# A change to a kernel

A Trainium2 kernel in raw Bass. Each change is traced through the code before it is run; then its result is given, and at the end why.

## The inputs

The reference program's inputs, by name, type and shape:

~~~text
x: float32 [2, 1024, 256]
ctx_1024: float32 [2, 154, 256]
g_xattn: float32 [4]
g_ffn: float32 [4]
L0_xattn_Wq: float32 [256, 256]
L0_xattn_Wk: float32 [256, 256]
L0_xattn_Wv: float32 [256, 256]
L0_xattn_gru_wih: float32 [768, 256]
L0_xattn_gru_whh: float32 [768, 256]
L0_xattn_gru_bih: float32 [768]
L0_xattn_gru_bhh: float32 [768]
L0_xattn_slot_norm_w: float32 [256]
L0_xattn_input_norm_w: float32 [256]
L0_ffn_packed_weight: int32 [16384]
L0_ffn_weight_scale: float32 [1]
L0_ffn_bias: float32 [256]
L1_xattn_wq: float32 [256, 256]
L1_xattn_bq: float32 [256]
L1_xattn_wk: float32 [256, 256]
L1_xattn_bk: float32 [256]
L1_xattn_wv: float32 [256, 256]
L1_xattn_bv: float32 [256]
L1_xattn_wo: float32 [256, 256]
L1_xattn_bo: float32 [256]
L1_ffn_weight: float32 [256, 256]
L1_ffn_aux_weight1: float32 [256, 256]
L1_ffn_aux_weight2: float32 [256, 256]
L1_ffn_bias: float32 [256]
L2_xattn_Wq: float32 [256, 256]
L2_xattn_bq: float32 [256]
L2_xattn_Wk: float32 [256, 256]
L2_xattn_bk: float32 [256]
L2_xattn_Wv: float32 [256, 256]
L2_xattn_bv: float32 [256]
L2_xattn_Wo: float32 [256, 256]
L2_xattn_bo: float32 [256]
L2_ffn_Wr: float32 [8, 256]
L2_ffn_br: float32 [8]
L2_ffn_W1: float32 [8, 1024, 256]
L2_ffn_b1: float32 [8, 1024]
L2_ffn_W2: float32 [8, 256, 1024]
L2_ffn_b2: float32 [8, 256]
L3_xattn_Wq: float32 [256, 256]
L3_xattn_bq: float32 [256]
L3_xattn_Wk: float32 [256, 256]
L3_xattn_bk: float32 [256]
L3_xattn_Wv: float32 [256, 256]
L3_xattn_bv: float32 [256]
L3_ffn_router_w: float32 [32, 256]
L3_ffn_router_bias: float32 [32]
L3_ffn_gate_w: float32 [32, 128, 256]
L3_ffn_up_w: float32 [32, 128, 256]
L3_ffn_down_w: float32 [32, 256, 128]
L3_ffn_sgate_w: float32 [512, 256]
L3_ffn_sup_w: float32 [512, 256]
L3_ffn_sdown_w: float32 [256, 512]
~~~

## The kernel

This version passes the check below. Parts that the changes do not touch are left out, as marked.

~~~python
import itertools
from contextlib import ExitStack
import concourse.bass as bass
from concourse import mybir
F32 = mybir.dt.float32
BF16 = mybir.dt.bfloat16
I32 = mybir.dt.int32
U32 = mybir.dt.uint32
ALU = mybir.AluOpType
ACT = mybir.ActivationFunctionType
AX = mybir.AxisListType
P = 128
B, S, D, M = 2, 1024, 256, 154
C = D // P
T = B * S // P
GT = 4
GN = GT * P
G = T // GT
GB = G // B
# ... lines 20 to 29 left out
SPARE = E4 * REGION
EX = 12
DX = D + EX
# ... lines 33 to 40 left out
class Chain:
    def __init__(self, eng, sem, per_turn=0, turn=0):
        self.eng, self.sem, self.n = eng, sem, 0
        self.base, self.per_turn = turn * per_turn, per_turn
    def step(self, ins):
        ins.then_inc(self.sem, 1)
        self.n += 1
    def settle(self, n=None):
        self.eng.wait_ge(self.sem, self.base + (self.n if n is None else n))
    def close(self):
        assert self.n == self.per_turn, (self.n, self.per_turn)
class Series:
    def __init__(self, sem, totals):
        self.sem, self.base, n = sem, {}, 0
# ... lines 55 to 57 left out
    def at(self, stage, n):
        return self.sem, self.base[stage] + n
# ... lines 60 to 64 left out
    def at(self, stage, n):
        return self.series[stage % 2].at(stage, n)
def weight(ap):
    return ap.rearrange("(c p) n -> p c n", p=P)
def build(nc, d, out, last_stage):
    ctx = ExitStack()
    with ctx:
        def sb(name, shape, dt=F32):
            return ctx.enter_context(nc.sbuf_tensor(name, shape, dt))
        def sem(name):
            return ctx.enter_context(nc.semaphore(name))
        def series(name, totals):
            return Series(sem(name), totals)
        psum = ctx.enter_context(nc.psum_tensor("psum", [P, 8, 512], F32))
        bank = [psum[:, i] for i in range(8)]
        x_tok = sb("x_tok", [P, T, D])
        ident = sb("ident", [P, P])
        ones = sb("ones", [P, P])
        ctxT = sb("ctxT", [P, C, BM])
        tanh_g = sb("tanh_g", [P, 8])
# ... lines 85 to 92 left out
        xn = sb("xn", [P, G, GT, DX])
# ... lines 94 to 97 left out
        add_row = sb("add_row", [P, 5, D])
# ... lines 99 to 105 left out
        hT = carve(C * T * P).rearrange("p (c n) -> p c n", c=C)
        read_once = used[0]
        wqkv0 = carve(3 * C * D).rearrange("p (w c n) -> p w c n", w=3, c=C)
        wih = carve(C * 3 * D).rearrange("p (c n) -> p c n", c=C)
        read_once_end = used[0]
        whh = carve(C * 3 * D).rearrange("p (c n) -> p c n", c=C)
        vec0 = carve(16 * C).rearrange("p (v c) -> p v c", c=C)
        squares_at = used[0]
        sq = carve(2 * C * GN).rearrange("p (q c n) -> p q c n", q=2, c=C)
# ... lines 115 to 193 left out
        wtri = side[:, 0:3 * C * D].rearrange("p (w c n) -> p w c n", w=3, c=C)
        wtri12 = side[:, 1536:2560].rearrange("p (w c n) -> p w c n", w=2, c=C)
# ... lines 196 to 243 left out
        before = sb("before", [P, P], BF16)
# ... lines 245 to 383 left out
                ring[op] = len(emptied_by)
                emptied_by.append("vector" if op[0] in ("untangle", "project", "tri") else "scalar")
# ... lines 386 to 393 stand in the diff
        rows_loaded = sem("rows_loaded")
        w3_loaded = sem("w3_loaded")
        wmha_loaded = [sem(f"wmha_loaded{l}") for l in range(2)]
        rows_ready = sem("rows_ready")
# ... lines 398 to 402 left out
        tri_folded = sem("tri_folded")
        tri_copied = sem("tri_copied")
# ... lines 405 to 410 left out
        ring_emptied = {k: sem(f"ring_emptied_{k}") for k in ("scalar", "vector")}
        most_done, most_found = sem("most_done"), sem("most_found")
# ... lines 413 to 419 stand in the diff
        expert5_loaded = sem("expert5_loaded")
        w1_tile = [sem(f"w1_tile{u}") for u in range(2)]
# ... lines 422 to 455 left out
        gains_ready = sem("gains_ready")
# ... lines 457 to 459 left out
        xnT_ready = series("xnT_ready", {0: G * C, 1: G, 5: G * C, 6: 2 * G * C})
        late_turns = {turn: i for i, turn in enumerate(((6, 0), (6, 1), (6, 2), (7, 0), (6, 3), (7, 1), (7, 2), (7, 3)))}
        h_ready = sem("h_ready")
# ... lines 463 to 466 left out
        context_copied = series("context_copied", {"gained": C, "kq": C, "vw": 4})
        sq_ready = sem("sq_ready")
        ms_ready = sem("ms_ready")
# ... lines 470 to 480 left out
        gate_done = {k: sem(f"gate_{k}_done") for k in ("hn", "r", "z", "xn")}
        gate_read = {k: sem(f"gate_{k}_read") for k in ("hn", "r", "z", "xn")}
# ... lines 483 to 508 left out
        def turn_late(pe, s, g):
            i, b = late_turns[s, g], late_bank(s, g)
            pe.wait_ge(*xn_ready.at(s, g + 1))
            for c in range(C):
                if b == 0 and i:
                    pe.wait_ge(*xnT_ready.at(6, (i - 1) * C + c + 1))
# ... lines 515 to 517 left out
        def copy_late(act, s, g):
            i, b = late_turns[s, g], late_bank(s, g)
            for c in range(C):
                act.wait_ge(*turned.at(6, i * C + c + 1))
                act.activation(place(s, g)[:, c], bank[b + c][:], ACT.Copy).then_inc(xnT_ready.sem, 1)
        logit_bank, rank_bank = bank[4][:, 0:GT * E4], bank[5][:, 0:GT * E4]
        def logits_tensor(pe, g):
            pe.wait_ge(wr7_loaded, 2 * 16)
            pe.wait_ge(*xnT_ready.at(6, (late_turns[7, g] + 1) * C))
# ... lines 527 to 553 left out
        def hot_vector(dve, ch, g):
# ... lines 555 to 557 left out
                dve.memset(r["earlier"][:, 0], 0.0).then_inc(earlier_ready.sem, 1)
            dve.wait_ge(*logits_done.at(7, g + 1))
            dve.tensor_tensor(r["logits"], logit_bank.rearrange("p (t e) -> p t e", t=GT),
                              br7.unsqueeze(1).broadcast_to([P, GT, E4]), ALU.add).then_inc(logits_read.sem, 1)
# ... lines 562 to 587 left out
                dve.tensor_tensor(r["earlier"][:, n + 1], r["earlier"][:, n], r["any_hot"][:, t],
                                  ALU.add).then_inc(earlier_ready.sem, 1)
# ... lines 590 to 614 left out
        def tiles_vector(dve, ch):
# ... lines 616 to 625 left out
            dve.tensor_scalar(r["tiles_b"][0:E4], ones[0:E4], r["count"][0:E4, 0:1], None, ALU.mult).then_inc(tiles_ready.sem, 1)
# ... lines 627 to 648 left out
        def route_tensor(pe, s, wr, wr_loaded, free):
# ... lines 650 to 654 left out
            for g in range(G):
                turn_group(pe, s, g)
                pe.wait_ge(*xnT_ready.at(s, (g + 1) * C))
# ... lines 658 to 672 left out
            pe.matmul(bank[5][0:E, 0:1], r["earlier"][:, T], ones_bf[:, 0:1], start=True, stop=True).then_inc(count_done.sem, 1)
# ... lines 674 to 685 left out
        def route_vector(dve, ch, s, br):
# ... lines 687 to 689 left out
            for g in range(G):
                ts_ = slice(g * GT, (g + 1) * GT)
                dve.wait_ge(*logits_done.at(s, g + 1))
                dve.tensor_tensor(r["logits"][:, ts_], bank[2 + g % 2][:, 0:GT * E].rearrange("p (t e) -> p t e", t=GT),
                                  br.unsqueeze(1).broadcast_to([P, GT, E]), ALU.add).then_inc(logits_read.sem, 1)
# ... lines 695 to 716 left out
                        ins = dve.tensor_tensor(r["earlier"][:, n + 1], r["earlier"][:, n], r["any_hot"][:, n], ALU.add)
                    else:
                        ins = dve.tensor_copy(r["earlier"][:, 1], r["any_hot"][:, 0])
# ... lines 720 to 727 left out
            dve.tensor_scalar(r["tiles_b"][0:E], ones[0:E], r["count"][0:E, 0:1], None, ALU.mult).then_inc(tiles_ready.sem, 1)
# ... lines 729 to 751 left out
        def scatter_gpsimd(pool):
# ... lines 753 to 755 left out
            for n in range(T):
                pool.indirect_dma_start(xs5, bass.IndirectOffsetOnAxis(route[5]["slot_i"][:, n, 0:1].bitcast(U32), 0),
                                        xn[:, n // GT, n % GT, 0:D5], None).then_inc(scattered.sem, 16)
        def scatter7_gpsimd(pool, g):
            pool.wait_ge(*slots_ready.at(7, g + 1))
            for t in range(GT):
                n = g * GT + t
                for k in range(K4):
                    pool.indirect_dma_start(xs7, bass.IndirectOffsetOnAxis(r7["slot_i"][:, n, k:k + 1].bitcast(U32), 0),
                                            xn[:, g, t], None).then_inc(scattered.sem, 16)
# ... lines 766 to 831 left out
        def quads_sync(sp):
            def load(q, v):
                for t in range(4):
                    row = sp.value_load(first_row[0:1, bass.ds(4 * q + t, 1)], min_val=0, max_val=SPARE * P)
# ... lines 836 to 995 left out
        def last_group_vector(dve, ch):
            first = 4 * (G - 1)
# ... lines 998 to 1161 left out
        def single_context_tensor(pe):
# ... lines 1163 to 1166 left out
            pe.transpose(bank[0][0:3, 0:P], max6[:, 0:3], ident[:]).then_inc(max_turned, 1)
            pe.wait_ge(max_diag, 1)
            pe.matmul(bank[1][:, 0:3], ones[0:3], max6[0:3, 4:7], start=True, stop=True).then_inc(max_spread, 1)
# ... lines 1170 to 1201 left out
        def single_context_vector(dve, ch):
# ... lines 1203 to 1214 left out
            dve.tensor_scalar(max6[0:3, 4:7], ident[0:3, 0:3], max6[0:3, 3:4], None, ALU.mult).then_inc(max_diag, 1)
# ... lines 1216 to 1234 left out
        def single_tensor(pe):
            def scores(g):
                b = g // GB
                turn_late(pe, 6, g)
                pe.wait_ge(*xnT_ready.at(6, (late_turns[6, g] + 1) * C))
# ... lines 1240 to 1300 left out
        def single_scalar(act):
# ... lines 1302 to 1307 left out
            for g in range(G):
# ... lines 1309 to 1323 left out
                act.activation(probs6T[:, u], bank[4], ACT.Copy).then_inc(main_copied6, 1)
# ... lines 1325 to 1334 left out
        def single_vector(dve, ch):
# ... lines 1336 to 1376 left out
            norm = iter(())
            for g in range(G):
# ... lines 1379 to 1392 left out
                norm = next_norm_parts(dve, ch, 6, g)
# ... lines 1394 to 1425 left out
        def layer_norm_parts(dve, ch, s, g):
            u = g % 2
            for t in range(GT):
                ch.step(dve.bn_stats(stats[:, u, t], x_tok[:, g * GT + t]))
                k = ch.n
                yield True
            ch.settle(k)
            for t in range(GT):
                ch.step(dve.bn_aggr(meanvar[:, u, t], stats[:, u, t]))
            k = ch.n
            yield True
            ch.settle(k)
            v, y, t_ = (nwt[:, u, k, 0:GT] for k in range(3))
            ch.step(dve.tensor_scalar(v, meanvar[:, u, :, 1], LN_EPS, None, ALU.add))
            k = ch.n
            yield
            ch.settle(k)
            yield from rsqrt_newton(ch, v, y, t_)
            if s in ln_ready:
                dve.scalar_tensor_tensor(shift_ln[:, g], meanvar[:, u, :, 0], -1.0, y, ALU.mult, ALU.mult)
                dve.tensor_copy(scale_ln[:, g], y).then_inc(ln_ready[s], 1)
                yield
                return
            for t in range(GT):
                ins = dve.tensor_scalar(xn[:, g, t, 0:D], x_tok[:, g * GT + t], meanvar[:, u, t, 0:1],
                                        nwt[:, u, 1, t:t + 1], ALU.subtract, ALU.mult)
                if t == GT - 1:
                    ins.then_inc(xn_ready.of(s), 1)
                k = ch.n
                yield True
        def together(*works):
            works = list(works)
            while works:
                works = [w for w in works if next(w, works) is not works]
        def run(parts, between=()):
            between = iter(between)
# ... lines 1462 to 1479 stand in the diff
                ins = act.activation(xn[:, g, t, 0:D], x_tok[:, g * GT + t], ACT.Identity, bias=shift_ln[:, g, t:t + 1],
                                     scale=scale_ln[:, g, t:t + 1])
            ins.then_inc(xn_ready.of(s), 1)
        def gain(s):
            k = (4 if s % 2 else 0) + s // 2
            return tanh_g[:, k:k + 1]
        last_turn = ITERS - 1
# ... lines 1487 to 1505 stand in the diff
                    pool.wait_ge(sinv_ready, it * B + b + 1)
                    if b == 0:
                        pool.wait_ge(h_ready, it * 8 + 8)
                    pool.tensor_tensor(vWs[:, b], vW[:, b], sinv[:, 0, b:b + 1].broadcast_to([P, 3 * D]), ALU.mult)
                    pool.tensor_tensor(vWsr[0:MS, b], vWr[0:MS, b], sinv[0:MS, 1, b:b + 1].broadcast_to([MS, D]),
                                       ALU.mult).then_inc(vws_ready, 1)
                if it is not last_turn:
                    for q in range(G - 1):
                        squares(it + 1, q)
# ... lines 1515 to 1543 left out
        def mha_rows_gpsimd(pool, l):
            row = add_row[:, 1 + l]
            pool.wait_ge(rows_ready, 2)
# ... lines 1547 to 1550 left out
            pool.tensor_tensor(row, row, crow[:, l], ALU.add).then_inc(rows_summed, 1)
            pool.wait_ge(rows_summed, l + 1)
            pool.tensor_tensor(row, row, gain(2 + 2 * l).broadcast_to([P, D]), ALU.mult).then_inc(cvec_ready.sem, 1)
# ... lines 1554 to 1589 left out
        def add_row_gpsimd(pool, s, k, g):
            pool.wait_ge(*xn_ready.at(s, g + 1))
            xs = x_tok[:, g * GT:(g + 1) * GT]
            pool.tensor_tensor(xs, xs, add_row[:, k].unsqueeze(1).broadcast_to([P, GT, D]), ALU.add).then_inc(row_added.sem, 1)
        def context_slots_tensor(pe):
            pe.wait_ge(c_sq, 1)
# ... lines 1596 to 1602 stand in the diff
                    for c in range(C):
                        ins = pe.matmul(bank[2 + 2 * w + o][:, 0:BM], wqkv0[:, 1 + w, c, o * P:(o + 1) * P],
                                        PnT[:, c], start=(c == 0), stop=(c == C - 1))
                    ins.then_inc(context_summed.sem, 1)
# ... lines 1607 to 1612 stand in the diff
                                    start=(c == 0), stop=(c == C - 1))
                ins.then_inc(context_summed.sem, 1)
            pe.wait_ge(c_kv_copied, 4)
            half = 3 * D // 2
            for b in range(B):
                if b:
                    pe.wait_ge(*context_copied.at("vw", 1))
# ... lines 1620 to 1624 left out
                if b:
                    pe.wait_ge(*context_copied.at("vw", 2))
                for c in range(C):
                    for j in range(3):
                        ins = pe.matmul(bank[6][32 * j:32 * j + MR, 0:D], kvT[:, 1, c, b * M + P:(b + 1) * M],
# ... lines 1630 to 1655 stand in the diff
                    if q >= 2:
                        pe.wait_ge(spread_copied, it * 6 + q - 1)
                    pe.matmul(bank[(q + 1) % 2][:], ones[:], diag[:, q % 2], start=True, stop=True).then_inc(spread_ready, 1)
                for q in range(G):
                    pe.wait_ge(h_ready, it * 8 + 2 * q + 2)
                    if q == 1:
# ... lines 1662 to 1668 stand in the diff
                    elif q == 3:
                        for k in range(G):
# ... lines 1671 to 1673 left out
                    b = q // GB
                    for dst, keys0 in ((main, [kqT[:, c, b * M:b * M + P] for c in range(C)]),
                                       (rem[0:MS], [kqR[:, c, b].rearrange("p j m -> p (j m)") for c in range(C)])):
                        for c in range(C):
                            ins = pe.matmul(dst, keys0[c], hT[:, c, q * GN:(q + 1) * GN], start=(c == 0),
# ... lines 1679 to 1685 left out
                def recurrent_part(q, o, blocks=("hn", "r", "z")):
                    j = 2 * q + o
                    h = [hT[:, c, q * GN:(q + 1) * GN] for c in range(C)]
                    for k in blocks:
# ... lines 1690 to 1695 left out
                        ins = gate_block(k, cols, [whh[:, c] for c in range(C)], h, True, k == "hn")
                        if k == "hn":
                            ins.then_inc(gate_done["hn"], 1)
                def input_part(q, o):
                    j, b = 2 * q + o, q // GB
                    n0 = (q % GB) * GN
                    pe.wait_ge(attn_ready, it * G + q + 1)
                    if o == 0 and q % GB == 0:
# ... lines 1704 to 1709 stand in the diff
                                  e_rem[rows, b, n0:n0 + GN], start=(k == "xn"), stop=False,
                                  tile_position=(32 * gate, 0))
                    for gate, k in enumerate(("r", "z", "xn")):
                        cols = slice(gate * D + o * P, gate * D + (o + 1) * P)
                        gate_block(k, cols, [vWs[:, b]], [e_main[:, b, n0:n0 + GN]], False, True).then_inc(gate_done[k], 1)
                def row_sums(b):
# ... lines 1716 to 1718 left out
                    for i in range(GB):
                        q = b * GB + i
                        pe.matmul(bank[1][32 * q:32 * q + 32], sinv_rep[:, 0, b], e_main[:, b, i * GN:(i + 1) * GN],
# ... lines 1722 to 1744 left out
                for q in range(1, G):
# ... lines 1746 to 1748 left out
                    input_part(q, 0)
                    if it is last_turn:
# ... lines 1751 to 1757 stand in the diff
                    input_part(q, 1)
            with pe.Fori(0, ITERS - 1) as it:
                turn(it)
            turn(last_turn)
        def finish_slots_tensor(pe, q):
            pe.wait_ge(h_ready, 8 * ITERS + 2 * q + 2)
# ... lines 1764 to 1785 left out
        def tern_product_tensor(pe, g):
            if g == 0:
                pe.wait_ge(tern_ready, 4)
            pe.wait_ge(*xnT_ready.at(1, g + 1))
# ... lines 1790 to 1809 left out
        def mha_context_tensor(pe, part):
            if part == 0:
                pe.wait_ge(wmha_loaded[0], 6 * 16)
                pe.wait_ge(h_ready, 8 * ITERS + 8)
# ... lines 1814 to 1824 left out
        def mha_tensor(pe):
# ... lines 1826 to 1835 left out
            def turn(n, c):
                l, g = divmod(n, G)
                pe.wait_ge(*xn_ready.at(2 + 2 * l, g + 1))
                if n == 0:
                    pe.wait_ge(h_ready, 8 * ITERS + 8)
# ... lines 1841 to 1948 left out
            def tri(g, half):
                pe.wait_ge(*emptied(("tri_turn", g, C - 1)))
                dst = fill(("tri", g, half))
                for t in range(2):
                    for c in range(C):
                        n0 = (2 * half + t) * P
                        ins = pe.matmul(dst[:, t * D:(t + 1) * D], xnT[:, 1, c, n0:n0 + P], wtri12[:, 1, c],
                                        start=(c == 0), stop=(c == C - 1))
                ins.then_inc(ring_filled, 1)
            for op in flow():
# ... lines 1959 to 1964 left out
                elif op[0] == "product":
                    tern_product_tensor(pe, op[1])
# ... lines 1967 to 1988 stand in the diff
                act.wait_ge(*context_summed.at("kq", o + 1))
                if o == 0:
                    act.wait_ge(c_rms, 2)
                for b in range(B):
                    act.activation(kqR[:, o, b, :, 0:MR],
                                   bank[2 + o][:, b * M + P:(b + 1) * M].unsqueeze(1).broadcast_to([P, 3, MR]), ACT.Copy,
                                   scale=vec0[:, SLOTW, o:o + 1])
                act.activation(kqT[:, o], bank[2 + o][:, 0:BM], ACT.Copy, scale=vec0[:, SLOTW, o:o + 1]).then_inc(context_copied.sem, 1)
            half = 3 * D // 2
            for b in range(B):
                act.wait_ge(*context_summed.at("vw", b * 2 + 1))
                for h in range(2):
                    ins = act.activation(vW[:, b, h * half:(h + 1) * half], bank[4 + h][:, 0:half], ACT.Copy)
# ... lines 2002 to 2012 stand in the diff
                def copy_spread(q):
                    act.wait_ge(spread_ready, it * 8 + q + 1)
                    act.activation(spread[:, q], bank[(q + 1) % 2][:], ACT.Copy).then_inc(spread_copied, 1)
# ... lines 2016 to 2021 left out
                def gates(q, o):
                    j = 2 * q + o
                    for k, dst, bias, fn in (("hn", gate_u, 5, ACT.Identity), ("r", gate_r, 0, ACT.Tanh),
                                             ("z", gate_z, 1, ACT.Tanh)):
                        act.wait_ge(gate_done[k], it * 8 + j + 1)
                        if k == "hn" and j >= 2:
                            act.wait_ge(h_ready, 8 + it * 8 + j - 1)
                        act.activation(dst[:, o], bank[dict(hn=4, r=5, z=6)[k]][:], fn, bias=bsum[:, bias, o:o + 1],
                                       scale=0.5).then_inc(gate_read[k], 1)
                def candidate(q, o):
                    j = 2 * q + o
                    act.wait_ge(gate_read["xn"], it * 8 + 8 + j + 1)
                    act.activation(cand[:, o], cand[:, o], ACT.Tanh, bias=vec0[:, BIH + 2, o:o + 1]).then_inc(cand_ready, 1)
# ... lines 2035 to 2057 left out
        def tern_scalar(act, g):
# ... lines 2059 to 2061 left out
            act.activation(qT[:, g % 2].rearrange("p c n -> p (c n)"), bank[2].bitcast(BF16), ACT.Copy).then_inc(xnT_ready.sem, 1)
# ... lines 2063 to 2085 left out
        def mha_scalar(act):
# ... lines 2087 to 2091 left out
            def turn(n, c):
                src = filled(("turn", n, c))
                act.activation(xnT[:, 0, c], src, ACT.Copy).then_inc(ring_emptied["scalar"], 1)
# ... lines 2095 to 2098 left out
            def shift(n):
                src = filled(("shift", n))
                act.activation(negT[:, n % 2], src.bitcast(BF16)[:, 0:GN], ACT.Copy).then_inc(ring_emptied["scalar"], 1)
# ... lines 2102 to 2105 left out
            def values(n, r):
                src = filled(("values", n, r))
                act.activation(heads[:, r % 2], src, ACT.Copy).then_inc(ring_emptied["scalar"], 1)
            def back(n, c):
                src = filled(("back", n, c))
                act.activation(headsT[:, c], src, ACT.Copy).then_inc(ring_emptied["scalar"], 1)
            def tri_turn(g, c):
                src = filled(("tri_turn", g, c))
                act.activation(xnT[:, 1, c], src, ACT.Copy).then_inc(ring_emptied["scalar"], 1)
            def tanh(g):
                act.wait_ge(*emptied(("tri", g, 1)))
                act.activation(tri_out[:, g % 2], tri_out[:, g % 2], ACT.Tanh).then_inc(tri_tanh, 1)
            def normalise(s, g):
                normalise_scalar(act, s, g)
            for op in flow():
                if op[0] == "context":
                    mha_context_scalar(act, *op[1:])
                elif op[0] in ("norm1", "norm2"):
                    normalise_scalar(act, int(op[0][4]), op[1])
                elif op[0] == "tern_turn":
                    tern_scalar(act, op[1])
# ... lines 2127 to 2137 stand in the diff
            dve.tensor_scalar(bsum[:, 5], vec0[:, BHH + 2], 0.5, None, ALU.mult).then_inc(c_rms, 1)
            dve.wait_ge(*context_summed.at("squares", 1))
            v, y, t_ = (spread[:, k, 0:BM] for k in range(3))
            ch.step(dve.tensor_scalar(v, bank[6][:, 0:BM], 1.0 / D, RMS_EPS, ALU.mult, ALU.add))
# ... lines 2142 to 2148 stand in the diff
        def slot_iterations_vector(dve, main):
            steps = sem("slot_steps")
            def turn(it):
                ch = Chain(dve, steps, SLOT_STEPS, it)
                def diagonal(q, col, j):
                    if j >= 2:
                        dve.wait_ge(spread_ready, it * 8 + j - 1)
                    dve.tensor_tensor(diag[:, q % 2].rearrange("p (t n) -> p t n", t=GT),
                                      ident[:].unsqueeze(1).broadcast_to([P, GT, P]),
                                      col.unsqueeze(2).broadcast_to([P, GT, P]), ALU.mult).then_inc(diag_ready, 1)
                dve.wait_ge(ms_ready, it * G + G)
# ... lines 2160 to 2166 left out
                def scale_scores(q):
# ... lines 2168 to 2172 left out
                    for k, (src, dst, n) in enumerate(((main, e_main, P), (rem, e_rem, MS))):
                        dve.tensor_tensor_reduce(dst[0:n, b, n0:n0 + GN], src[0:n, :], spread[0:n, q], 1.0, -3.0e38,
                                                 ALU.mult, ALU.max, mx[0:n, k, b, q % GB:q % GB + 1]).then_inc(scores_scaled, 1)
# ... lines 2176 to 2206 left out
                def argument(q, o):
# ... lines 2208 to 2211 left out
                    dve.wait_ge(gate_done["xn"], it * 8 + j + 1)
                    dve.tensor_tensor(cand[:, o], bank[7][:], gate_u[:, o], ALU.add).then_inc(gate_read["xn"], 1)
                def new_slots(q, o):
# ... lines 2215 to 2218 left out
                    dve.wait_ge(gate_done["xn"], it * 8 + 2 * q + 2)
# ... lines 2220 to 2223 left out
                    dve.scalar_tensor_tensor(h, gate_r[:, o], 0.5, cand[:, o], ALU.mult, ALU.add).then_inc(h_ready, 1)
# ... lines 2225 to 2257 left out
                ch.close()
            with dve.Fori(0, ITERS - 1) as it:
# ... lines 2260 to 2266 stand in the diff
                dve.tensor_scalar(unpacked[:], packed[:], 2 * k, 3, ALU.arith_shift_right,
                                  ALU.bitwise_and).then_inc(unpacked_ready, 1)
                dve.wait_ge(unpacked_ready, k + 1)
                dve.tensor_scalar(tern[:, :, k * 64:(k + 1) * 64], unpacked[:], -1.0, None, ALU.add).then_inc(tern_ready, 1)
        def quantise(dve, ch, g):
            top, scale, back = (amax[:, g, k] for k in range(3))
            dve.wait_ge(*xn_ready.at(1, g + 1))
            ch.step(dve.tensor_reduce(top, xn[:, g, :, 0:D], AX.X, ALU.max, apply_absolute_value=True))
# ... lines 2275 to 2304 left out
        def finish_slots_vector(dve, ch, g):
            if g == 0:
                dve.wait_ge(gains_ready, 1)
# ... lines 2308 to 2354 left out
        def mha_vector(dve, ch):
            norms = {}
            early = {}
            def finish_early(name):
                while name in early:
                    first = next(iter(early))
                    for _ in early.pop(first):
                        pass
            def advance_early():
                pieces = 8
                while early and pieces > 0:
                    first = next(iter(early))
# ... lines 2367 to 2389 left out
            def project(n, half):
# ... lines 2391 to 2397 left out
                dve.scalar_tensor_tensor(xs, src, gain(s), xs, ALU.mult, ALU.add).then_inc(ring_emptied["vector"], 1)
                if half == 1:
                    dve.wait_ge(*emptied(("project", n, 1)))
                    dve.sem_inc(x_done.of(s), 1)
# ... lines 2402 to 2407 left out
            def settle(g):
                dve.wait_ge(tri_tanh, g + 1)
                xs = x_tok[:, g * GT:(g + 1) * GT].rearrange("p t d -> p (t d)")
                dve.scalar_tensor_tensor(xs, tri_out[:, g % 2], gain(3), xs, ALU.mult, ALU.add).then_inc(x_done.of(3), 1)
# ... lines 2412 to 2422 left out
            for op in flow():
# ... lines 2424 to 2435 left out
                elif op[0] == "finish":
# ... lines 2437 to 2440 left out
                    together(norm2, next_norm_parts(dve, ch, 0, 3))
# ... lines 2442 to 2445 left out
                elif op[0] == "norm2":
                    finish_early(("tern", op[1]))
# ... lines 2448 to 2463 stand in the diff
                sp.dma_start(add_row[:, k], d[name].partition_broadcast(P)).then_inc(rows_loaded, 16)
            for k, name in enumerate(("tri_wT", "tri_a1T", "tri_a2")):
                sp.dma_start(wtri[:, k], weight(d[name])).then_inc(w3_loaded, 16)
            if last_stage >= 5:
                sp.wait_ge(route_consts, 1)
                sp.dma_start(xs5.rearrange("(t p) d -> p t d", p=P),
                             zeros[:, 0:D5].unsqueeze(1).broadcast_to([P, NT2, D5])).then_inc(zeroed, 16)
                for n, first in enumerate(range(0, SPARE + 1, 64)):
                    many = min(64, SPARE + 1 - first)
                    sp.dma_start(xs7[first * P:(first + many) * P].rearrange("(t p) d -> p t d", p=P),
                                 zeros[:].unsqueeze(1).broadcast_to([P, many, DX])).then_inc(zeroed, 16)
            if last_stage >= 2:
                sp.wait_ge(*context_copied.at("vw", 4))
                for l in range(2):
                    sp.dma_start(vmha[:, l], d[f"vec{l + 1}"].rearrange("p (v c) -> p v c", c=C)).then_inc(wmha_loaded[0], 16)
                for l in range(2):
                    if l:
                        sp.wait_ge(ms_ready, ITERS * G)
                    for k, name in enumerate(("wq", "wk", "wv", "wo")):
                        sp.dma_start(wmha[l][:, k], weight(d[f"{name}{l + 1}"])).then_inc(wmha_loaded[l], 16)
            if last_stage >= 5:
                sp.wait_ge(*x_done.at(3, G))
                sp.dma_start(b2row, d["b2"].partition_broadcast(P)).then_inc(w5_loaded, 16)
                sp.dma_start(br5, d["br5"].partition_broadcast(P)).then_inc(w5_loaded, 16)
                sp.dma_start(b1col, d["b1"]).then_inc(w5_loaded, 16)
                sp.dma_start(wr5, weight(d["wr5"])).then_inc(w5_loaded, 16)
                sp.dma_start(wr7, weight(d["wr7"])).then_inc(wr7_loaded, 16)
                sp.dma_start(br7, d["br7"].partition_broadcast(P)).then_inc(wr7_loaded, 16)
                sp.wait_ge(*x_done.at(4, G))
                for k, name in enumerate(("wk6", "wv6", "wq6")):
                    sp.dma_start(w6[:, k], weight(d[name])).then_inc(w6_loaded, 16)
                sp.dma_start(vec6, d["vec6"].rearrange("p (v c) -> p v c", c=C)).then_inc(w6_loaded, 16)
                for e in range(E2):
                    sp.dma_start(W2[:, e].rearrange("p (k n) -> p k n", n=D), weight(d["W2"][e * F2:(e + 1) * F2])).then_inc(expert5_loaded, 16)
# ... lines 2498 to 2501 left out
            if last_stage >= 7:
                sp.wait_ge(*x_done.at(5, G))
                sp.dma_start(sgate, weight(d["sgate"])).then_inc(ws_loaded, 16)
                sp.dma_start(sup, weight(d["sup"])).then_inc(ws_loaded, 16)
                sp.dma_start(sdown, weight(d["sdown"])).then_inc(ws_loaded, 16)
# ... lines 2507 to 2519 left out
        def _(pool):
            pool.iota(pidx[:, 0:1], [[0, 1]], base=0, channel_multiplier=1).then_inc(masks_made, 1)
            pool.memset(ones[:], 1.0).then_inc(consts_made, 1)
            pool.wait_ge(consts_made, 1)
            pool.affine_select(ident[:], ones[:], [[-1, P]], ALU.is_equal, 0.0, base=0,
                               channel_multiplier=1).then_inc(consts_made, 1)
            if last_stage >= 5:
                route_constants_gpsimd(pool)
            pool.wait_ge(ctx_loaded, 16)
# ... lines 2529 to 2540 stand in the diff
            pool.wait_ge(rows_ready, 2)
# ... lines 2542 to 2544 left out
            if last_stage >= 5:
                tokens = xn[:].rearrange("p g t d -> p (g t) d")[:, :, D + 1:D + 4]
# ... lines 2547 to 2566 left out
        def _(pe):
# ... lines 2568 to 2577 left out
            if last_stage >= 7:
                quads_tensor(pe)
                for k in range(4 * (G - 1), 4 * G):
                    shared_hidden(pe, k)
                pe.wait_ge(*out_ready.at(7, NQ))
# ... lines 2583 to 2590 stand in the diff
                mha_scalar(act)
            if last_stage >= 5:
# ... lines 2593 to 2602 left out
        def _(dve):
            ch = Chain(dve, dve_step)
# ... lines 2605 to 2614 stand in the diff
                mha_vector(dve, ch)
            if last_stage >= 5:
# ... lines 2617 to 2674 left out
~~~

## The check

Each version is built for the chip and then run in the instruction-level simulator with its race detector on. The run must end, and the outputs must be finite and agree with the reference within bounds. A version can fail by a data race, a semaphore race, a deadlock, NaN or inf, wrong values, a read of memory that it has not written, or a refusal by the build. The simulator fills memory that was never written with NaN and refuses most reads of bytes that still belong to an earlier tile. The race detector takes semaphore waits and drains, with what follows from them, as order. Queue order serves between TensorE's matmuls and transposes, except in the row-tile case below; on another engine it does not order a compute instruction's write after an earlier compute instruction's read, whatever the distance. It also counts as data races, when nothing orders them, two engines on one PSUM bank and 32-partition quadrant, reads included; two matmuls from different row tiles of one tiling mode into one bank and quadrant; and two Pool instructions in which different Q7 cores both read or both write the same 16 partitions, the cores being counted from each operand's start partition. A wait on an engine's compute instruction covers its earlier compute instructions. Most reads of SBUF or PSUM bytes last written under another tensor's name are refused, padding included.

## Change 1, to the kernel above

~~~diff
--- before.py
+++ after.py
@@ -386,8 +386,7 @@
         weighed_at = {(n, r): 5 * n + k for n in range(SLOTS) for k, r in enumerate((4, 0, 1, 2, 3))}
         x_loaded = [sem(f"x_loaded{b}") for b in range(B)]
         ctx_loaded = sem("ctx_loaded")
-        gains_loaded = sem("gains_loaded")
-        w0_loaded = sem("w0_loaded")
+        ctxw_loaded, w0_loaded = (sem(k) for k in ("ctxw_loaded", "w0_loaded"))
         unpacked_ready = sem("unpacked_ready")
         out_stored = sem("out_stored")
         w1_loaded = sem("w1_loaded")
@@ -413,7 +412,7 @@
         weigh_done, weighed = sem("weigh_done"), sem("weighed")
         neg_split = sem("neg_split")
         rows_summed = sem("rows_summed")
-        ln_ready = {s: sem(f"ln_ready{s}") for s in (1, 2, 3, 4, 6, 7)}
+        ln_ready = {s: sem(f"ln_ready{s}") for s in (0, 1, 2, 3, 4, 6, 7)}
         route_consts = sem("route_consts")
         zeroed = sem("zeroed")
         w5_loaded = sem("w5_loaded")
@@ -1462,18 +1461,18 @@
             for _ in parts:
                 next(between, None)
                 next(between, None)
-        def turn_group(pe, s, g):
+        def turn_group(pe, s, g, first=0):
             pe.wait_ge(*xn_ready.at(s, g + 1))
             for c in range(C):
                 if g >= 1:
                     pe.wait_ge(*xnT_ready.at(s, (g - 1) * C + c + 1))
                 for t in range(GT):
-                    ins = pe.transpose(bank[c][:, t * P:(t + 1) * P], xn[:, g, t, c * P:(c + 1) * P], ident[:])
+                    ins = pe.transpose(bank[first + c][:, t * P:(t + 1) * P], xn[:, g, t, c * P:(c + 1) * P], ident[:])
                 ins.then_inc(turned.sem, 1)
-        def copy_turned(act, s, g, dst):
+        def copy_turned(act, s, g, dst, first=0):
             for c in range(C):
                 act.wait_ge(*turned.at(s, g * C + c + 1))
-                act.activation(dst[:, c], bank[c][:], ACT.Copy).then_inc(xnT_ready.sem, 1)
+                act.activation(dst[:, c], bank[first + c][:], ACT.Copy).then_inc(xnT_ready.sem, 1)
         def normalise_scalar(act, s, g):
             act.wait_ge(ln_ready[s], g + 1)
             for t in range(GT):
@@ -1487,19 +1486,24 @@
         def slot_iterations_gpsimd(pool):
             for k in ("hn", "r", "z", "xn"):
                 pool.sem_inc(gate_read[k], 8)
-            pool.wait_ge(*xnT_ready.at(0, GB * C))
-            pool.sem_inc(h_ready, 4)
             def squares(turn, q, first=False):
                 pool.wait_ge(h_ready, turn * 8 + 2 * q + 2)
                 if not first:
                     pool.wait_ge(ms_ready, turn * G + q - 1)
                 pool.tensor_tensor(sq[:, q % 2], hT[:, :, q * GN:(q + 1) * GN], hT[:, :, q * GN:(q + 1) * GN],
                                    ALU.mult).then_inc(sq_ready, 1)
-            for q in range(G - 1):
+            for q in range(G):
                 if q == GB:
-                    pool.wait_ge(*xnT_ready.at(0, G * C))
-                    pool.sem_inc(h_ready, 4)
-                squares(0, q, first=(q < 2))
+                    pool.wait_ge(rows_loaded, 5 * 16)
+                    pool.wait_ge(gains_ready, 1)
+                    row = add_row[:, 0]
+                    pool.tensor_tensor(row, row, gain(1).broadcast_to([P, D]), ALU.mult).then_inc(rows_ready, 1)
+                    row = add_row[:, 3]
+                    pool.tensor_tensor(row, row, gain(6).broadcast_to([P, D]), ALU.mult).then_inc(rows_ready, 1)
+                pool.wait_ge(*xnT_ready.at(0, (q + 1) * C))
+                pool.sem_inc(h_ready, 2)
+                if q < G - 1:
+                    squares(0, q, first=(q < 2))
             def turn(it):
                 squares(it, G - 1)
                 for b in range(B):
@@ -1596,7 +1600,7 @@
             for c in range(C):
                 ins = pe.matmul(bank[6][:, 0:BM], ones[:], sq[:, 0, c, 0:BM], start=(c == 0), stop=(c == C - 1))
             ins.then_inc(context_summed.sem, 1)
-            pe.wait_ge(w0_loaded, 6 * 16)
+            pe.wait_ge(ctxw_loaded, 4 * 16)
             pe.wait_ge(*context_copied.at("gained", C))
             for w in range(2):
                 for o in range(C):
@@ -1607,6 +1611,7 @@
             for g in range(GB):
                 turn_group(pe, 0, g)
             pe.wait_ge(c_kv_copied, 2)
+            pe.wait_ge(w0_loaded, 2 * 16)
             for o in range(C):
                 for c in range(C):
                     ins = pe.matmul(bank[2 + o][:, 0:BM], wqkv0[:, 0, c, o * P:(o + 1) * P], kvT[:, 0, c],
@@ -1630,26 +1635,31 @@
                                         wih[:, c, j * D:(j + 1) * D], start=(c == 0), stop=(c == C - 1),
                                         tile_position=(0, 32 * j))
                 ins.then_inc(context_summed.sem, 1)
-            tri_fold_tensor(pe)
-            for g in range(GB, G):
-                turn_group(pe, 0, g)
+                if b == 0:
+                    pe.wait_ge(*xnT_ready.at(0, GB * C))
+                for _ in square_sums(pe, 0, b):
+                    pass
+            pe.wait_ge(*context_copied.at("kq", C))
+            turn_group(pe, 0, GB, 2)
+            tri_fold_tensor(pe, 0)
+            turn_group(pe, 0, GB + 1, 2)
+            for _ in square_sums(pe, 0, GB):
+                pass
+            tri_fold_tensor(pe, 1)
         sums_bank = (0, 2, 3, 1)
+        def square_sums(pe, turn, q):
+            pe.wait_ge(sq_ready, turn * G + q + 1)
+            for t in range(GT):
+                for c in range(C):
+                    ins = pe.matmul(bank[0][:, q * GT + t:q * GT + t + 1], sq[:, q % 2, c, t * P:(t + 1) * P],
+                                    ones[:, 0:1], start=(c == 0), stop=(c == C - 1))
+                if t == GT - 1:
+                    ins.then_inc(ms_ready, 1)
+                yield
         def slot_iterations_tensor(pe):
-            pe.wait_ge(*context_copied.at("kq", C))
             pe.wait_ge(*context_copied.at("vw", 4))
             pe.wait_ge(*xnT_ready.at(0, G * C))
-            def square_sums(turn, q):
-                pe.wait_ge(sq_ready, turn * G + q + 1)
-                for t in range(GT):
-                    for c in range(C):
-                        ins = pe.matmul(bank[0][:, q * GT + t:q * GT + t + 1], sq[:, q % 2, c, t * P:(t + 1) * P],
-                                        ones[:, 0:1], start=(c == 0), stop=(c == C - 1))
-                    if t == GT - 1:
-                        ins.then_inc(ms_ready, 1)
-                    yield
-            for q in range(G - 1):
-                for _ in square_sums(0, q):
-                    pass
+            pe.wait_ge(w1_loaded, 3 * 16)
             def turn(it):
                 def spread_group(q):
                     pe.wait_ge(diag_ready, it * G + q + 1)
@@ -1662,7 +1672,7 @@
                         pe.wait_ge(gate_read["hn"], it * 8 + 8)
                         pe.wait_ge(gate_read["r"], it * 8 + 8)
                     elif q == 2:
-                        for _ in square_sums(it, G - 1):
+                        for _ in square_sums(pe, it, G - 1):
                             pass
                         pe.wait_ge(gate_read["z"], it * 8 + 8)
                         pe.wait_ge(gate_read["xn"], it * 8 + 8)
@@ -1704,6 +1714,8 @@
                         pe.wait_ge(vws_ready, it * B + b + 1)
                     if j >= 1:
                         pe.wait_ge(gate_read["xn"], it * 8 + 8 + j)
+                    else:
+                        pe.wait_ge(tri_copied, 2)
                     for gate, k in enumerate(("r", "z", "xn")):
                         rows = slice(32 * gate, 32 * gate + MR)
                         pe.matmul(bank[dict(r=5, z=6, xn=7)[k]][:], vWsr[rows, b, o * P:(o + 1) * P],
@@ -1751,7 +1763,7 @@
                         finish_slots_tensor(pe, q - 1)
                     recurrent_part(q, 1)
                     if it is not last_turn:
-                        for _ in square_sums(it + 1, q - 1):
+                        for _ in square_sums(pe, it + 1, q - 1):
                             pass
                     elif q >= 2:
                         tern_turn_tensor(pe, q - 2)
@@ -1967,22 +1979,24 @@
                 elif op[0] not in ("tanh", "settle", "normalise", "norm1", "norm2"):
                     dict(second=second, turn=turn, query=query, most=most, shift=shift, weigh=weigh, rests=rests, values=values,
                          untangle=untangle, back=back, project=project, tri_turn=tri_turn, tri=tri)[op[0]](*op[1:])
-        def tri_fold_tensor(pe):
-            pe.wait_ge(w3_loaded, 3 * 16)
-            for k in range(2):
-                if k:
-                    pe.wait_ge(tri_copied, 1)
-                for o in range(C):
-                    for c in range(C):
-                        ins = pe.matmul(bank[7][:, o * D:(o + 1) * D], wtri[:, 1 - k, c, o * P:(o + 1) * P],
-                                        wtri[:, 2, c] if k == 0 else wtri12[:, 0, c], start=(c == 0), stop=(c == C - 1))
-                ins.then_inc(tri_folded, 1)
-            pe.wait_ge(tri_copied, 2)
+        def tri_fold_tensor(pe, k):
+            if k:
+                pe.wait_ge(tri_copied, 1)
+            else:
+                pe.wait_ge(w3_loaded, 3 * 16)
+            for o in range(C):
+                for c in range(C):
+                    ins = pe.matmul(bank[7][:, o * D:(o + 1) * D], wtri[:, 1 - k, c, o * P:(o + 1) * P],
+                                    wtri[:, 2, c] if k == 0 else wtri12[:, 0, c], start=(c == 0), stop=(c == C - 1))
+            ins.then_inc(tri_folded, 1)
         def context_slots_scalar(act):
             act.wait_ge(ctx_loaded, 16)
-            act.wait_ge(w0_loaded, 6 * 16)
+            act.wait_ge(ctxw_loaded, 4 * 16)
             for c in range(C):
                 act.activation(PnT[:, c], ctxT[:, c], ACT.Copy, scale=vec0[:, INW, c:c + 1]).then_inc(context_copied.sem, 1)
+            act.activation(tanh_g[:], tanh_g[:], ACT.Tanh).then_inc(gains_ready, 1)
+            for g in range(GB):
+                normalise_scalar(act, 0, g)
             for g in range(GB):
                 copy_turned(act, 0, g, hT[:, :, g * GN:(g + 1) * GN])
             for o in range(C):
@@ -2002,11 +2016,12 @@
                 ins.then_inc(context_copied.sem, 1)
                 act.wait_ge(*context_summed.at("vw", b * 2 + 2))
                 act.activation(vWr[0:MS, b], bank[6][0:MS, 0:D], ACT.Copy).then_inc(context_copied.sem, 1)
-            for k in range(2):
+            for g in range(GB, G):
+                normalise_scalar(act, 0, g)
+            for k, g in enumerate(range(GB, G)):
+                copy_turned(act, 0, g, hT[:, :, g * GN:(g + 1) * GN], 2)
                 act.wait_ge(tri_folded, k + 1)
                 act.activation(wtri12[:, k].rearrange("p c n -> p (c n)"), bank[7][:], ACT.Copy).then_inc(tri_copied, 1)
-            for g in range(GB, G):
-                copy_turned(act, 0, g, hT[:, :, g * GN:(g + 1) * GN])
         def slot_iterations_scalar(act):
             act.wait_ge(c_rms, 4)
             def turn(it):
@@ -2127,11 +2142,10 @@
                 elif op[0] not in ("most", "untangle", "project", "tri", "settle", "rests", "finish", "product"):
                     dict(second=second, turn=turn, query=query, shift=shift, weigh=weigh, values=values, back=back, tri_turn=tri_turn,
                          tanh=tanh, normalise=normalise)[op[0]](*op[1:])
-        def context_slots_vector(dve):
+        def context_slots_vector(dve, ch, norms):
             dve.memset(share32, 1.0 / 32).then_inc(c_rms, 1)
             dve.memset(kqR[:], 0.0).then_inc(c_rms, 1)
-            dve.wait_ge(w0_loaded, 6 * 16)
-            ch = Chain(dve, sem("ctx_steps"))
+            dve.wait_ge(ctxw_loaded, 4 * 16)
             ch.step(dve.tensor_tensor(bsum[:, 0:2], vec0[:, BIH:BIH + 2], vec0[:, BHH:BHH + 2], ALU.add))
             ch.settle()
             dve.tensor_scalar(bsum[:, 0:2], bsum[:, 0:2], 0.5, None, ALU.mult).then_inc(c_rms, 1)
@@ -2142,7 +2156,10 @@
             ch.settle()
             for _ in rsqrt_newton(ch, v, y, t_):
                 pass
+            dve.wait_ge(x_loaded[0], 16)
             for k in range(4):
+                for norm in norms:
+                    next(norm)
                 dve.wait_ge(*context_summed.at("kv", k + 1))
                 dve.tensor_tensor(kvT[:, k // 2, k % 2], bank[2 + k][:, 0:BM], y, ALU.mult).then_inc(c_kv_copied, 1)
         SLOT_STEPS = 2 + 3 * NEWTON + 2 * 2 + 2 * 1 + 2 * 1 + 8 * 3
@@ -2260,7 +2277,7 @@
                 turn(it)
             turn(last_turn)
         def unpack_ternary_vector(dve):
-            dve.wait_ge(w1_loaded, 2 * 16)
+            dve.wait_ge(w1_loaded, 3 * 16)
             for k in range(4):
                 if k:
                     dve.wait_ge(tern_ready, k)
@@ -2448,16 +2465,19 @@
             finish(5)
         @block.sync
         def _(sp):
-            for b in range(B):
+            def load_x(b):
                 sp.dma_start(x_tok[:, b * T // B:(b + 1) * T // B],
                              d["x"][b * S:(b + 1) * S].rearrange("(t p) d -> p t d", p=P)).then_inc(x_loaded[b], 16)
             sp.dma_start(ctxT[:], d["ctxT"].rearrange("(c p) n -> p c n", p=P)).then_inc(ctx_loaded, 16)
-            sp.dma_start(tanh_g[:], d["gains"].partition_broadcast(P)).then_inc(gains_loaded, 16)
-            for k, name in enumerate(("wq0", "wk0", "wv0")):
-                sp.dma_start(wqkv0[:, k], weight(d[name])).then_inc(w0_loaded, 16)
+            sp.dma_start(vec0[:, 0:8], d["vec0"].rearrange("p (v c) -> p v c", c=C)).then_inc(ctxw_loaded, 16)
+            sp.dma_start(tanh_g[:], d["gains"].partition_broadcast(P)).then_inc(ctxw_loaded, 16)
+            sp.dma_start(wqkv0[:, 1], weight(d["wk0"])).then_inc(ctxw_loaded, 16)
+            sp.dma_start(wqkv0[:, 2], weight(d["wv0"])).then_inc(ctxw_loaded, 16)
+            load_x(0)
+            sp.dma_start(wqkv0[:, 0], weight(d["wq0"])).then_inc(w0_loaded, 16)
             sp.dma_start(wih, weight(d["wih"])).then_inc(w0_loaded, 16)
-            sp.dma_start(whh, weight(d["whh"])).then_inc(w0_loaded, 16)
-            sp.dma_start(vec0[:, 0:8], d["vec0"].rearrange("p (v c) -> p v c", c=C)).then_inc(w0_loaded, 16)
+            load_x(1)
+            sp.dma_start(whh, weight(d["whh"])).then_inc(w1_loaded, 16)
             sp.dma_start(packed[:], weight(d["packed"])).then_inc(w1_loaded, 16)
             sp.dma_start(wscale[:], d["wscale"].partition_broadcast(P)).then_inc(w1_loaded, 16)
             for k, name in enumerate(("row1", "row2", "row4", "row6", "row3")):
@@ -2529,12 +2549,6 @@
             pool.tensor_tensor(sq[:, 0, :, 0:BM], ctxT[:], ctxT[:], ALU.mult).then_inc(c_sq, 1)
             pool.wait_ge(consts_made, 2)
             pool.tensor_copy(ident_bf[:], ident[:]).then_inc(consts_made, 1)
-            pool.wait_ge(rows_loaded, 5 * 16)
-            pool.wait_ge(gains_ready, 1)
-            row = add_row[:, 0]
-            pool.tensor_tensor(row, row, gain(1).broadcast_to([P, D]), ALU.mult).then_inc(rows_ready, 1)
-            row = add_row[:, 3]
-            pool.tensor_tensor(row, row, gain(6).broadcast_to([P, D]), ALU.mult).then_inc(rows_ready, 1)
             pool.wait_ge(*context_summed.at("squares", 1))
             slot_iterations_gpsimd(pool)
             mha_constants_gpsimd(pool)
@@ -2583,8 +2597,6 @@
                 shared_down_tensor(pe, G - 1)
         @block.scalar
         def _(act):
-            act.wait_ge(gains_loaded, 16)
-            act.activation(tanh_g[:], tanh_g[:], ACT.Tanh).then_inc(gains_ready, 1)
             context_slots_scalar(act)
             slot_iterations_scalar(act)
             if last_stage >= 4:
@@ -2605,10 +2617,12 @@
             if last_stage >= 4:
                 mha_masks_vector(dve, ch)
             for b in range(B):
-                dve.wait_ge(x_loaded[b], 16)
-                together(*(layer_norm_parts(dve, ch, 0, b * GB + k) for k in range(GB)))
+                norms = [layer_norm_parts(dve, ch, 0, b * GB + k) for k in range(GB)]
                 if b == 0:
-                    context_slots_vector(dve)
+                    context_slots_vector(dve, ch, norms)
+                else:
+                    dve.wait_ge(x_loaded[b], 16)
+                together(*norms)
             unpack_ternary_vector(dve)
             slot_iterations_vector(dve, ch)
             if last_stage >= 4:
~~~

### Trace

1. The diff in order.
- `gains_loaded` goes; `ctxw_loaded` joins `w0_loaded`. `ln_ready` gains key 0.
- `turn_group` and `copy_turned` take `first`, a bank offset.
- Pool: `h_ready` is raised by 2 four times instead of by 4 twice, and the `add_row` products move to q == GB.
- PE context: split load waits, `square_sums` hoisted (bank 0), turns 2 and 3 in banks 2 and 3, `tri_fold_tensor` split (bank 7). The `tri_copied` >= 2 wait leaves it and goes to `input_part` at j == 0.
- PE slot loop: new wait on `w1_loaded`.
- ACT: tanh of the gains moves, stage 0 normalising moves to ACT, and turned copies are paired with fold copies.
- DVE: the main chain and the norms are threaded through `context_slots_vector`. `unpack_ternary_vector` waits for 48.
- SP: loads reordered; `whh` counts on `w1_loaded`.

2. Load counts. `ctxw_loaded` gets vec0, tanh_g, wk0, wv0 = 4*16. `w0_loaded` gets wq0, wih = 2*16. `w1_loaded` gets whh, packed, wscale = 3*16. Every printed wait asks for the full total, so no partial count is read. The wq0 product follows `w0_loaded` >= 32, and so do the later products that use `wih`. `whh` is read only in `recurrent_part`, after `w1_loaded` >= 48. ACT reads tanh_g after `ctxw_loaded` 64. These close.

3. DVE norms. B = 2, GT = 4, G = 4, GB = 2. In `context_slots_vector`, k = 0..3 each take one `next` from g = 0 and g = 1, which are the four `bn_stats` yields; x_loaded[0] is waited first. `together` then finishes them. Could g = 2 overwrite meanvar[:, 0] while g = 0's `shift_ln` instruction still reads it? `bn_aggr` of g = 2 follows `ch.settle(k)` on `bn_stats` steps issued after that read, and a wait on an instruction covers its earlier ones. Closed.

4. Stage 0 normalising on ACT. `ln_ready[0]` reaches g+1 after shift and scale are written; ACT then writes `xn` and raises `xn_ready`. Pool's `add_row_gpsimd` waits on `xn_ready`, which covers ACT's reads of x_tok and, through `ln_ready`, DVE's. Is there a cycle? DVE reaches ln_ready 1 after kv 1..4 on PE, which need from ACT only "gained", done before it normalises. PE then turns g = 0, 1. For g = 2, 3, ACT normalises after all four vw copies, and those need only PE, whose new waits need xnT 4 and sq_ready 1 and 2. Pool supplies these from xnT 2 and 4. No cycle.

5. Pool start. q = 0: xnT 2, h_ready 2, squares 0. q = 1: xnT 4, h_ready 4, squares 1. q = 2: rows, xnT 6, h_ready 6, and squares 2 waits for ms_ready 1, given by PE's early sums. q = 3: xnT 8, h_ready 8. `rows_loaded` depends on SP loads with no waits before them. DVE raises `h_ready` only after ms_ready 4, past this point. Closed.

6. Banks 0 to 3. Early sums write bank 0 columns 0..3 after `xnT_ready` >= 4, so ACT's last copies of banks 0 and 1 are done. Sums for q = 1, 2 write columns 4..11; turns 2 and 3 no longer touch bank 0. Banks 2 and 3 were read by DVE (`c_kv_copied` 4 waited) and by ACT (`kq` C waited). Turn 3 waits for xnT 5 and 6, the copies of turn 2 in those banks. Closed.

7. Bank 7. PE runs fold 0, ACT copies it (`tri_copied` 1), PE turns g = 3, sums q = 2, and runs fold 1 into bank 7. ACT's order for k = 1 is copy_turned of g = 3 (raising xnT to 8), wait tri_folded 2, then `act.activation(wtri12[:, k]..., bank[7][:], ACT.Copy)` and tri_copied 2. So xnT 8 comes before the bank 7 read and says nothing about its end. The removed line `pe.wait_ge(tri_copied, 2)` had covered it.

8. Is `input_part(0, 0)` the first later writer of bank 7? The score loop runs first in the turn. It waits, at q == 1, for gate_read hn and r (banks 4 and 5 by `dict(hn=4, r=5, z=6)`), and at q == 2 for gate_read z and xn (banks 6 and 7). Only the readers of those banks raise these counts. Each group has two outputs, `main` and `rem`. Bank 0 still holds the sums. That places q = 0 in banks 2 and 3, q = 1 in 4 and 5, and q = 2 in 6 and 7. The assignment of `main` and `rem` itself is left out, but the printed waits have no other purpose in sight.

9. At it = 0, q = 2, what orders PE's `rem` matmul into bank 7 after ACT's fold 1 copy? `w1_loaded`, vw 4 and xnT 8 all precede that copy. h_ready 6 comes from Pool after xnT 6. `square_sums(pe, 0, 3)` waits for sq_ready 4, which Pool gives after h_ready 8 and ms_ready 2. gate_read z and xn are already 8 from Pool's `sem_inc`. ACT's next signals, from `copy_spread`, need diagonals that need ms_ready 4, which this same q == 2 branch raises. None leads back to tri_copied 2. The new wait stands in `input_part`, after all four score groups.

10. So the ACT read and the PE write meet in bank 7 with nothing between them. The Trainium skill's PSUM page says two engines on one bank and quadrant at once collide, without arbitration; the race detector needs only the missing order. `rem` covers partitions 0 to MS-1, inside the partitions that ACT reads.

11. Forecast. The loads, chain, semaphores and other banks close. The unordered bank 7 accesses in turn 0 are present on every schedule, early in the run, and rest on one inferred bank assignment. A data race is the expected first failure.

Verdict before the run: it fails with a data race (chance of passing: 14 in 100).

### Result

The version failed with a data race.

~~~text
PsumBankConflict: PSUM bank conflict (core 0): PE WRITE(psum) and the earlier Activation READ(psum) both use PSUM bank 7, partitions 0-31, and nothing orders them: the earlier instruction is Activation instruction #41 and engine PE is only synchronized with Activation instructions through #40.
Prior Instruction I-9184 : ACT Activation wait:S[tri_folded]>=2 out=[dt.float32@side_set+2048:[[4608, 128], [1, 512]]] in=[dt.float32@psum_set+3584:[[4096, 128], [1, 512]], 0, 1, 0] func=ActivationFunctionType.Copy  update:S[tri_copied]++1
Current Instruction I-1871 :  PE Matmult out=[dt.float32@psum_set+3584:[[4096, 96], [1, 512]]] in=[dt.float32@arena_set+1024:[[32768, 128], [1, 512]], dt.float32@arena_set+17440:[[32768, 128], [1, 96]]] start_tensor_calc=True stop_tensor_calc=False tile_size=(128, 128) tile_position=(0, 0) 
~~~

## Trying a fix

Steps 7 to 10 found it: I-9184 is fold 1's ACT copy, Activation #41; I-1871 is the `rem` matmul on bank 7, 96 rows, with PE synchronized only through #40. `tri_copied` >= 2 must precede the q == 2 scores; the `input_part` wait comes too late.

~~~diff
--- before.py
+++ after.py
@@ -1673,4 +1673,5 @@
                         pe.wait_ge(gate_read["r"], it * 8 + 8)
                     elif q == 2:
+                        pe.wait_ge(tri_copied, 2)
                         for _ in square_sums(pe, it, G - 1):
                             pass
~~~

The wait covers instruction #41 before the q == 2 scores write bank 7. Fold 1 is issued earlier on PE, and the copy needs nothing from the slot turns, so no cycle arises; later turns find the count already at 2. The `input_part` wait stays harmlessly. The first run stopped in turn 0, so a left-out alias touched by the reordered loads or by stage 0 normalising on ACT could still show. A pass is more likely than not. Chance of passing: 80 in 100.

The patched version passed the check.

The run confirms that the wait placed before the q == 2 scores closes the bank 7 race without a deadlock; the patched version was not run on a chip. It cures the fault and keeps the change. In turn 0 the wait also holds back the `square_sums` group in the same branch, though that group writes bank 0; in later turns the count is already at 2. The j == 0 wait in `input_part`, after the score groups, is likely redundant now.

## Why change 1 failed

Before change 1, `pe.wait_ge(tri_copied, 2)` at the end of `tri_fold_tensor` kept later PE writes of bank 7 behind ACT's second fold copy.

Rule, from the check and the Trainium skill's PSUM page: two engines on one bank and quadrant need an order, and the hardware does not arbitrate. A chip could report a collision if the two overlap in time, and could put wrong data in `wtri12` if they overlap or the matmul writes before the copy has read (not run).

The trace in hindsight. The forecast before the run was right. Steps 7 to 9 decided it: "xnT 8 comes before the bank 7 read and says nothing about its end", and no other wait before q == 2 leads to `tri_copied` 2. One sentence of step 8 is false as written: "Only the readers of those banks raise these counts" leaves out Pool's `pool.sem_inc(gate_read[k], 8)`, which step 9 itself uses; the conclusion does not depend on it. In step 9's "`w1_loaded`, vw 4 and xnT 8 all precede that copy", the `w1_loaded` loads do not wait for the copy, so the conclusion stands. Step 8 inferred from the `gate_read` waits which banks hold `main` and `rem`, since that assignment is left out. The message settles that a 96-partition score matmul writes bank 7; its moving operand at 1024 is 2 * GN, which fits q == 2 if `hT` starts the arena. The patched version shows that the loads, chain, banks 0 to 3 and Pool counts of steps 2 to 6 raise no complaint under this check, and that the earlier wait makes no cycle.

To carry over. When a semaphore wait is moved later, list every access to the memory that it guarded, in PSUM by bank and quadrant, between the old and new places; a wait on the reader engine's previous instruction does not cover the read itself.
